# A change to a kernel

A Trainium2 kernel in raw Bass for eight cores. Each change is traced through the code before it is run; then its result is given, and at the end why.

## The inputs

From the reference program:

~~~python
kernel_name = 'mk_sandwich_d1_jaxref_1024_fff1e0'
def setup_inputs(seed: int = 0):
    np.random.seed(seed)
    _w = jnp.asarray
    def _L0_attn_setup():
        import jax, jax.numpy as jnp
        import numpy as np
        DIM_Q = 1024
        DIM_K = 1024
        DIM_V = 1024
        OUT_DIM = 1024
        B, N = (4, 2048)
        def _layer_norm(h, gamma, beta, eps=1e-05):
            mu = jnp.mean(h, axis=-1, keepdims=True)
            var = jnp.mean(jnp.square(h - mu), axis=-1, keepdims=True)
            return (h - mu) * jax.lax.rsqrt(var + eps) * gamma + beta
        key = jax.random.key(seed)
        ks = jax.random.split(key, 8)
        s_in = 1.0 / np.sqrt(DIM_Q)
        s_v = 1.0 / np.sqrt(DIM_V)
        return {'x': jax.random.normal(ks[0], (B, N, DIM_Q), dtype=jnp.float32), 'Wq': jax.random.normal(ks[1], (DIM_Q, DIM_K), dtype=jnp.float32) * s_in, 'Wk': jax.random.normal(ks[2], (DIM_Q, DIM_K), dtype=jnp.float32) * s_in, 'Wv': jax.random.normal(ks[3], (DIM_Q, DIM_V), dtype=jnp.float32) * s_in, 'Wfc': jax.random.normal(ks[4], (DIM_V, OUT_DIM), dtype=jnp.float32) * s_v, 'bfc': jax.random.normal(ks[5], (OUT_DIM,), dtype=jnp.float32) * 0.02, 'gamma': jnp.ones((DIM_V,), dtype=jnp.float32), 'beta': jnp.zeros((DIM_V,), dtype=jnp.float32)}
    _L0_attn_in = _L0_attn_setup()
    def _L0_ffn_setup():
        import jax, jax.numpy as jnp
        import numpy as np
        B, S, D = (8, 4096, 1024)
        E, R, K = (6, 16, 2)
        key = jax.random.key(seed)
        ks = jax.random.split(key, 9)
        sc = 0.02
        return {'x': jax.random.normal(ks[0], (B, S, D), jnp.float32), 'base_W': jax.random.normal(ks[1], (D, D), jnp.float32) * sc, 'base_b': jax.random.normal(ks[2], (D,), jnp.float32) * sc, 'shared_A': jax.random.normal(ks[3], (R, D), jnp.float32) * sc, 'shared_B': jax.random.normal(ks[4], (D, R), jnp.float32) * sc, 'routed_A': jax.random.normal(ks[5], (E, R, D), jnp.float32) * sc, 'routed_B': jax.random.normal(ks[6], (E, D, R), jnp.float32) * sc, 'router_W': jax.random.normal(ks[7], (E, D), jnp.float32) * sc, 'router_b': jax.random.normal(ks[8], (E,), jnp.float32) * sc}
    _L0_ffn_in = _L0_ffn_setup()
    _d = {
        "L0_attn_x": _L0_attn_in["x"],
        "L0_attn_Wq": _L0_attn_in["Wq"],
        "L0_attn_Wk": _L0_attn_in["Wk"],
        "L0_attn_Wv": _L0_attn_in["Wv"],
        "L0_attn_Wfc": _L0_attn_in["Wfc"],
        "L0_attn_bfc": _L0_attn_in["bfc"],
        "L0_attn_gamma": _L0_attn_in["gamma"],
        "L0_attn_beta": _L0_attn_in["beta"],
        "L0_ffn_base_W": _L0_ffn_in["base_W"],
        "L0_ffn_base_b": _L0_ffn_in["base_b"],
        "L0_ffn_shared_A": _L0_ffn_in["shared_A"],
        "L0_ffn_shared_B": _L0_ffn_in["shared_B"],
        "L0_ffn_routed_A": _L0_ffn_in["routed_A"],
        "L0_ffn_routed_B": _L0_ffn_in["routed_B"],
        "L0_ffn_router_W": _L0_ffn_in["router_W"],
        "L0_ffn_router_b": _L0_ffn_in["router_b"],
    }
    _x0 = _d["L0_attn_x"]
    _d["L0_attn_x"] = jax.random.normal(jax.random.fold_in(jax.random.key(seed), 1), (4, 8192, 1024), dtype=_x0.dtype)
    del _x0
    return _d
~~~

## The kernel

This version passes the check below. Parts that the changes do not touch are left out, as marked.

~~~python
import numpy as np
import concourse.bass as bass
import concourse.mybir as mybir
from concourse.bass_utils import run_bass_kernel_spmd
from contextlib import ExitStack
F32 = mybir.dt.float32
BF16 = mybir.dt.bfloat16
AF = mybir.ActivationFunctionType
ALU = mybir.AluOpType
AX = mybir.AxisListType
D = 1024
NCH = 8
SEQ = 8192
NBATCH = 4
NCORE = 8
GQ = 256
NG = 16
KT = 512
NKV = SEQ // KT
EPS = 1e-5
SCALE = 1.0 / 32.0
EXPB = -64.0
RING = 4
PTRING = 8
LAG = 2
XS = 3
XB = 3
NS = 118
NH = 113
ITEMS = []
for _c in range(NCH):
    ITEMS += [("wq", _c), ("wk", _c)]
ITEMS += [("x", t) for t in range(8)]
ITEMS += [("wv", c) for c in range(NCH)]
ITEMS += [("wf", c) for c in range(NCH)]
ITEMS += [("bw", c) for c in range(NCH)]
ITEMS += [("lb", 0)]
ITEMS += [("x", t) for t in range(8, 64)]
NTH = {it: n for n, it in enumerate(ITEMS)}
EPI = [["h0"], ["h1"], ["h2"], ["h3"], ["ss"], ["a0"], ["a1"], ["v0"], [],
       ["x0", "a2"], ["n0", "a3"], ["r0", "v1"], ["m0"], ["x1", "t0"],
       ["n1"], ["r1"], ["m1"], ["t1"], ["s"], ["gt"], [], ["w"], ["f0"],
       ["f1", "u0"], [], ["o0", "f2"], ["f3", "u1"], [], ["o1"]]
HELD = range(1, len(EPI) - EPI.index(["f0"]))
def kbs_of(g):
    kbs = list(range(g + 1))
    return kbs[::-1] if g % 2 == 1 else kbs
def diag(g, ms):
    return kbs_of(g)[ms // 4] == g
def half(g, ms):
    return diag(g, ms) and ms % 4 >= 2
def x_entries(tiles):
    n = len(tiles)
    out = []
    for k in range(n + 3):
        e = []
        for lag, st in ((3, "pt"), (2, "pb"), (1, "pr"), (0, "pa")):
            if 0 <= k - lag < n:
                e.append((st, 0, tiles[k - lag]))
        out.append(e)
    return out
def w_entries(items):
    n = len(items)
    out = []
    for k in range(n + 1):
        e = []
        if k >= 1:
            e.append(("wd", 0, items[k - 1]))
        if k < n:
            e.append(("ws", 0, items[k]))
        out.append(e)
    return out
def prep_of(g):
    nth = lambda k: [NTH[k, c] for c in range(NCH)]
    if g == 0:
        return (x_entries(list(range(4, 8))) + w_entries(nth("wv"))
                + w_entries(nth("wf")) + [[("cb", 0, 0)]])
    if g == 1:
        return (w_entries(nth("bw") + [NTH["lb", 0]])
                + x_entries(list(range(8, 12))))
    if g == 2:
        return x_entries(list(range(12, 20)))
    if g + 2 < NG:
        return x_entries(list(range(4 * g + 8, 4 * g + 12)))
    return []
def schedule():
    out = []
    for c in range(2 * NCH):
        out.append(("pc", 0, c))
    out.append(("A0", 0, 0))
    xe = x_entries(list(range(4)))
    for k in range(8):
        out.append(("A1", 0, k))
        if k < len(xe):
            out.extend(xe[k])
    out.append(("xh", 0, 0))
    for j in range(4):
        out.append(("q", 0, j))
    epi = []
    for g in range(NG):
        m_all = 4 * (g + 1)
        prep = prep_of(g)
        steps = list(range(0 if g == 0 else LAG, m_all))
        ne, npr = len(epi), len(prep)
        for n, ms in enumerate(steps):
            out.append(("S", g, ms))
            if ms >= 1 and diag(g, ms - 1):
                out.append(("mk", g, ms - 1))
            if ms >= LAG:
                out.append(("AV", g, ms - LAG))
            while epi and (ne - len(epi)) * len(steps) < ne * (n + 1):
                out.extend(epi.pop(0))
            held = epi and len(epi) in HELD
            while (prep and not held
                   and (npr - len(prep)) * len(steps) < npr * (n + 1)):
                out.extend(prep.pop(0))
        if diag(g, m_all - 1):
            out.append(("mk", g, m_all - 1))
        if g + 1 < NG:
            out.append(("xh", g + 1, 0))
            out.append(("q", g + 1, 0))
        out.append(("AV", g, m_all - 2))
        if g + 1 < NG:
            out.append(("q", g + 1, 1))
        out.append(("AV", g, m_all - 1))
        out.append(("rb", g, 0))
        out.append(("fin", g, 0))
        if g + 1 < NG:
            out.append(("q", g + 1, 2))
            out.append(("q", g + 1, 3))
            for ms in range(LAG):
                out.append(("S", g + 1, ms))
                if ms and diag(g + 1, ms - 1):
                    out.append(("mk", g + 1, ms - 1))
        epi = [[(s, g, 0) for s in turn] for turn in EPI]
    for turn in epi:
        out.extend(turn)
    return out
ORDER = schedule()
MBASE = [sum(4 * (k + 1) for k in range(g)) for g in range(NG)]
BANKS = ("S0", "S1", "O0", "O1", "O2", "O3", "E0", "E1")
A1_BANKS = ("S0", "S1", "O0", "O1", "O2", "O3", "S0", "S1")
ONE_E = ("q", "h0", "h1", "h2", "h3", "ss", "a0", "a1", "a2", "a3", "t0",
# ... lines 144 to 146 left out
    use, ebank, turn = {}, {}, 0
    for tag in ORDER:
        stage, g, ms = tag
# ... lines 150 to 159 left out
        elif stage in ONE_E:
# ... lines 161 to 169 left out
USE, EBANK = bank_uses()
def kv_loads():
    cache, used, count = {}, {}, [0] * RING
    loads, where = [], {}
    def slot(kb, future):
        for s, k in cache.items():
            if k == kb:
                return s
        if len(cache) < RING:
            s = len(cache)
        else:
            def nxt(k):
                return future.index(k) if k in future else 10 ** 9
            s = max(cache, key=lambda sl: nxt(cache[sl]))
        cache[s] = kb
        loads.append((kb, s, used.get(s, 0)))
        count[s] += 1
        return s
    for g in range(NG):
        kbs = kbs_of(g)
        slot_of = {kb: slot(kb, kbs) for kb in kbs[:RING - 1]}
        for ms in range(4 * (g + 1)):
            kbi, sbi = ms // 4, ms % 4
            if sbi == 0 and kbi + RING - 2 <= g:
                k2 = kbs[kbi + RING - 2]
                slot_of[k2] = slot(k2, kbs[max(0, kbi - 1):])
            s = slot_of[kbs[kbi]]
            where[g, ms] = (s, count[s])
            used[s] = MBASE[g] + ms + 1
    return loads, where
KV_LOADS, KV_AT = kv_loads()
MASKS = {}
for _tag in ORDER:
    if _tag[0] == "mk":
        MASKS[_tag[1], _tag[2]] = len(MASKS) + 1
def build():
    nc = bass.Bass("TRN2", target_bir_lowering=False,
# ... lines 207 to 209 left out
    def din(name, shape):
        dr[name] = nc.dram_tensor(name, shape, F32, kind="ExternalInput").ap()
# ... lines 212 to 223 left out
    out = nc.dram_tensor("out", [NG, 2, 128, D], F32,
                         kind="ExternalOutput").ap()
    kscr = nc.dram_tensor("kscr", [NKV, 128, NCH * KT], BF16,
                          kind="Internal").ap()
    vscr = nc.dram_tensor("vscr", [NKV, 128, 4 * D], BF16,
                          kind="Internal").ap()
    st = ExitStack()
    with st:
        def sb(name, shape, dt):
            return st.enter_context(nc.sbuf_tensor("s_" + name, shape, dt))
        def sem(name):
            return st.enter_context(nc.semaphore(name))
        psS = [st.enter_context(nc.psum_tensor(f"psS{b}", [128, 512], F32))
               for b in range(2)]
        psO = st.enter_context(nc.psum_tensor("psO", [128, 2048], F32))
        psE = st.enter_context(nc.psum_tensor("psE", [128, 1024], F32))
        wa = sb("wa", [128, NCH * D], BF16)
        wv = sb("wv", [128, NCH * D], BF16)
        wfc = sb("wfc", [128, NCH * D], BF16)
        bw = sb("bw", [128, NCH * D], BF16)
        ktile = sb("ktile", [128, RING * NCH * KT], BF16)
        vtile = sb("vtile", [128, RING * 4 * D], BF16)
        xh = sb("xh", [128, 2 * NCH * GQ], BF16)
        qp = sb("qp", [128, 2 * NCH * GQ], BF16)
        ptb = sb("ptb", [128, PTRING * GQ], BF16)
        acc = sb("acc", [128, 2 * GQ], F32)
        rinv = sb("rinv", [128, GQ], F32)
        tmp = sb("tmp", [128, 512], F32)
        xs = sb("xs", [128, XS * D], F32)
# ... lines 253 to 256 left out
        xk = sb("xk", [128, 2 * D], BF16)
        ks = sb("ks", [128, 2 * D], BF16)
# ... lines 259 to 262 left out
        lb = sb("lb", [128, D], BF16)
# ... lines 264 to 279 left out
        full = {b: sem(f"full_{b}") for b in BANKS}
        free = {b: sem(f"free_{b}") for b in BANKS}
        con = sem("consts")
        small_in = sem("small_in")
        bfc_in = sem("bfc_in")
# ... lines 285 to 291 left out
        prs_rdy = sem("prs_rdy")
        xk_rdy = sem("xk_rdy")
        ks_rdy = sem("ks_rdy")
        vst_out = [sem(f"vst_out{b}") for b in range(2)]
        kst_out = [sem(f"kst_out{b}") for b in range(2)]
        k_in = [sem(f"k_in{s}") for s in range(RING)]
        v_in = [sem(f"v_in{s}") for s in range(RING)]
        xh_in = [sem(f"xh_in{b}") for b in range(2)]
        xb_in = [sem(f"xb_in{b}") for b in range(XB)]
        mask_done = sem("mask_done")
        av_done = sem("av_done")
# ... lines 303 to 316 left out
        out_done = [sem(f"out_done{b}") for b in range(XB)]
        def bank_of(b):
            n = int(b[1])
            if b[0] == "S":
                return psS[n][:]
            return (psO if b[0] == "O" else psE)[:, n * 512:(n + 1) * 512]
        def pt_ap(m, lo=0):
            off = (m % PTRING) * GQ
            return ptb[:, off + lo:off + GQ]
        def xs_ap(n):
            return xs[:, (n % XS) * D:(n % XS + 1) * D]
        def xb_ap(g, qb):
            s = (2 * g + qb) % XB
            return xb[:, s * D:(s + 1) * D]
        def q_view(buf, g, c):
            o = (g % 2) * NCH * GQ
            return buf[:, o:o + NCH * GQ].rearrange(
                "p (s c q) -> p s c q", s=2, c=NCH)[:, :, c, :]
        def eb(tag):
            b = EBANK[tag]
            return psE[:, b * 512:(b + 1) * 512], f"E{b}"
        def after(tag, b):
            return USE[tag + (b,)] + 1
        with nc.Block() as block:
            @block.sync
            def _(e):
                seen = set()
                for kb, s, used in KV_LOADS:
                    if kb not in seen:
                        seen.add(kb)
                        for b in range(2):
                            e.wait_ge(kst_out[b], 16 * 2 * (kb + 1))
                            e.wait_ge(vst_out[b], 16 * 2 * (kb + 1))
                    if used:
                        e.wait_ge(av_done, used)
                    e.dma_start(
                        out=ktile[:, s * NCH * KT:(s + 1) * NCH * KT],
                        in_=kscr[kb]).then_inc(k_in[s], 16)
                    e.dma_start(
                        out=vtile[:, s * 4 * D:(s + 1) * 4 * D],
                        in_=vscr[kb]).then_inc(v_in[s], 16)
                for b in range(XB):
                    e.wait_ge(out_done[b], 16 * len(range(b, 2 * NG, XB)))
            @block.gpsimd
            def _(e):
                srcs = {"wq": "wqt", "wk": "wkt", "wv": "wv", "wf": "wfc",
                        "bw": "basewt", "x": "xkv"}
                def load(n):
                    if n >= len(ITEMS):
                        return
                    kind, c = ITEMS[n]
                    if n >= XS:
                        e.wait_ge(xs_free[n % XS], n // XS)
                    if kind == "lb":
                        e.dma_start(out=xs_ap(n)[0:NH, :],
                                    in_=dr["lb"]).then_inc(xs_in[n % XS], 16)
                    else:
                        e.dma_start(out=xs_ap(n),
                                    in_=dr[srcs[kind]][c]).then_inc(
                                        xs_in[n % XS], 16)
# ... lines 377 to 381 left out
                for o, i in ((wsm[:].rearrange("p (c o) -> p c o", o=NS),
# ... lines 383 to 387 left out
                             (rb12[:], dr["rb12"])):
                    e.dma_start(out=o, in_=i).then_inc(small_in, 16)
                for tag in ORDER:
                    stage, g, ms = tag
                    if stage in ("pc", "wd"):
                        load(ms + XS)
                    elif stage == "pb":
                        load(NTH["x", ms] + XS)
                        e.wait_ge(xk_rdy, ms + 1)
                        o = (ms % 2) * D
                        e.dma_start(
                            out=vscr[ms // 4][:, (ms % 4) * D:
                                              (ms % 4 + 1) * D],
                            in_=xk[:, o:o + D]).then_inc(vst_out[ms % 2],
                                                        16)
                    elif stage == "pt":
                        e.wait_ge(ks_rdy, ms + 1)
                        o = (ms % 2) * D
                        e.dma_start(
                            out=kscr[ms // 4][:, (ms % 4) * D:
                                              (ms % 4 + 1) * D],
                            in_=ks[:, o:o + D]).then_inc(kst_out[ms % 2],
                                                        16)
                    elif stage == "xh":
                        for b in range(2):
                            e.wait_ge(kst_out[b], 16 * 2 * (g + 1))
                        if g >= 2:
                            b = eb(("h3", g - 2, 0))[1]
                            e.wait_ge(full[b], after(("h3", g - 2, 0), b))
                        o = (g % 2) * NCH * GQ
                        e.dma_start(
                            out=xh[:, o:o + NCH * GQ].rearrange(
                                "p (s d) -> p s d", s=2),
                            in_=kscr[g].rearrange(
                                "p (s t d) -> p s t d", s=2, t=2)[:, :, 0, :],
                        ).then_inc(xh_in[g % 2], 16)
                    elif stage == "h0":
                        for qb in range(2):
                            n = 2 * g + qb
                            if n >= XB:
                                e.wait_ge(out_done[n % XB], 16 * (n // XB))
                            e.dma_start(out=xb_ap(g, qb),
                                        in_=dr["xq"][n]).then_inc(
# ... lines 431 to 437 left out
                for b in range(XB):
                    e.wait_ge(out_done[b], 16 * len(range(b, 2 * NG, XB)))
            @block.scalar
            def _(e):
                e.wait_ge(con, 1)
                for tag in ORDER:
# ... lines 444 to 486 left out
                    elif stage == "pr":
# ... lines 488 to 494 left out
                        if ms >= 2:
                            e.wait_ge(xk_rdy, ms - 1)
                        e.activation(out=sc_a[:, 2 + ms % 2:3 + ms % 2],
                                     in_=sc_a[:, 0:1], func=AF.Exp,
                                     scale=-0.5).then_inc(prs_rdy, 1)
                    elif stage == "pt":
                        bank, b = eb(tag)
                        e.wait_ge(full[b], after(tag, b))
                        if ms >= 2:
                            e.wait_ge(kst_out[ms % 2], 16 * (ms // 2))
                        o = (ms % 2) * D
                        e.activation(out=ks[:, o:o + D],
                                     in_=bank.bitcast(BF16),
                                     func=AF.Copy).then_inc(free[b], 1)
                        e.drain()
                        e.activation(out=sc_a[0:1, 30:31], in_=cst[0:1, 0:1],
                                     func=AF.Copy).then_inc(ks_rdy, 1)
                    elif stage == "q":
                        bank, b = eb(tag)
                        e.wait_ge(full[b], after(tag, b))
                        if g >= 2 and ms == 0:
                            e.wait_ge(av_done, MBASE[g - 1])
                        o = (g % 2) * NCH * GQ + ms * 512
                        e.activation(out=qp[:, o:o + 512], in_=bank,
# ... lines 519 to 634 left out
            def _(e):
# ... lines 636 to 640 left out
                e.memset(cbc[:], 0.0)
                e.drain()
                e.engine_nop().then_inc(con, 1)
                e.wait_ge(bfc_in, 16)
                e.wait_ge(small_in, 16 * 6)
                for tag in ORDER:
                    stage, g, ms = tag
                    if stage == "pc":
# ... lines 649 to 731 left out
                    elif stage == "pb":
                        n = NTH["x", ms]
                        o = (ms % 2) * 14
                        e.wait_ge(prs_rdy, ms + 1)
                        if ms >= 2:
                            e.wait_ge(vst_out[ms % 2], 16 * (ms // 2))
                            t2 = ("pt", 0, ms - 2)
                            b2 = eb(t2)[1]
                            e.wait_ge(full[b2], after(t2, b2))
                        e.tensor_scalar(
                            out=xk[:, (ms % 2) * D:(ms % 2 + 1) * D],
                            in0=xs_ap(n), scalar1=st_p[:, o + 12:o + 13],
                            scalar2=sc_a[:, 2 + ms % 2:3 + ms % 2],
                            op0=ALU.subtract, op1=ALU.mult).then_inc(
                                xs_free[n % XS], 1)
                        e.drain()
                        e.engine_nop().then_inc(xk_rdy, 1)
                    elif stage == "mk":
                        m = MBASE[g] + ms
                        b = f"S{m % 2}"
                        lo = 128 if ms % 4 >= 2 else 0
                        e.wait_ge(free[b], after(("S", g, ms), b))
                        pt = pt_ap(m)[:, lo:lo + 128]
                        e.tensor_mul(
                            out=pt, in0=pt,
                            in1=masks[:, (ms % 2) * 128:(ms % 2 + 1) * 128],
                        ).then_inc(mask_done, 1)
# ... lines 759 to 782 left out
                    elif stage == "fin":
                        e.drain()
                        e.wait_ge(av_done, MBASE[g] + 4 * (g + 1))
                        o = (g % 2) * NCH * GQ
                        y4 = xh[:, o:o + NCH * GQ].rearrange(
                            "p (s c q) -> p c s q", s=2, c=NCH)
                        for k in range(4):
                            if k:
                                e.drain()
                            e.tensor_mul(
# ... lines 793 to 795 left out
                                in1=rinv[:].unsqueeze(1).broadcast_to(
                                    [128, 2, GQ])).then_inc(free[f"O{k}"], 1)
                            e.drain()
                            y = y4[:, 2 * k:2 * k + 2]
# ... lines 800 to 804 left out
                    elif stage in ("a0", "a1", "a2", "a3"):
# ... lines 806 to 815 left out
                        e.scalar_tensor_tensor(
                            out=av[:, hh], in0=bank,
                            scalar=sc_a[:, 6 + qb:7 + qb], in1=cbc[:, hh],
                            op0=ALU.mult, op1=ALU.add).then_inc(free[b], 1)
                    elif stage in ("x0", "x1"):
                        qb = int(stage[1])
                        n = 2 * g + qb
                        e.wait_ge(ra_rdy, n + 1)
                        e.wait_ge(xb_in[n % XB], 16 * (n // XB + 1))
                        e.drain()
                        e.scalar_tensor_tensor(
                            out=xb_ap(g, qb), in0=av[:],
                            scalar=sc_a[:, 10 + qb:11 + qb], in1=xb_ap(g, qb),
                            op0=ALU.mult, op1=ALU.add).then_inc(x1_done, 1)
                    elif stage in ("n0", "n1"):
                        qb = int(stage[1])
# ... lines 832 to 920 left out
                    elif stage in ("o0", "o1"):
# ... lines 922 to 924 left out
                        for h in range(2):
# ... lines 926 to 928 left out
                            e.scalar_tensor_tensor(
                                out=x, in0=bank,
                                scalar=sc_a[:, 22 + qb:23 + qb], in1=x,
                                op0=ALU.mult, op1=ALU.add).then_inc(
                                    free[b], 1)
                            e.drain()
                            e.engine_nop().then_inc(out_rdy, 1)
            @block.tensor
            def _(e):
                def claim(tag, b):
                    if USE[tag + (b,)]:
                        e.wait_ge(free[b], USE[tag + (b,)])
                e.wait_ge(con, 1)
                e.wait_ge(small_in, 16 * 6)
                for tag in ORDER:
                    stage, g, ms = tag
                    if stage == "A0":
# ... lines 946 to 971 left out
                    elif stage == "cb":
                        e.wait_ge(wgt_rdy, 16)
                        for h in range(2):
                            b = f"E{h}"
                            claim(tag, b)
                            e.matmul(out=bank_of(b), lhsT=onesf[:],
                                     rhs=cbc[:, h * 512:(h + 1) * 512],
                                     start=True, stop=True).then_inc(
                                         full[b], 1)
                    elif stage == "pt":
                        bank, b = eb(tag)
                        e.wait_ge(xk_rdy, ms + 1)
                        claim(tag, b)
                        o = (ms % 2) * D
                        for c in range(NCH):
                            mm = e.transpose(
                                out=bank.bitcast(BF16)[
                                    :, c * 128:(c + 1) * 128],
                                in_=xk[:, o + c * 128:o + (c + 1) * 128],
                                identity=identb[:])
                        mm.then_inc(full[b], 1)
                    elif stage == "q":
                        bank, b = eb(tag)
                        if ms == 0:
                            e.wait_ge(xh_in[g % 2], 16 * (g // 2 + 1))
                            if g == 0:
                                for k in range(6, 8):
                                    b2 = A1_BANKS[k]
# ... lines 1000 to 1006 left out
                        for j in range(2):
                            for c in range(NCH):
                                o = c * D + (2 * ms + j) * 128
                                mm = e.matmul(
                                    out=bank[:, j * 256:(j + 1) * 256],
                                    lhsT=wa[:, o:o + 128],
                                    rhs=q_view(xh, g, c),
                                    start=c == 0, stop=c == NCH - 1)
                        mm.then_inc(full[b], 1)
                    elif stage == "S":
                        m = MBASE[g] + ms
                        b = f"S{m % 2}"
                        slot, nth = KV_AT[g, ms]
                        lo = 128 if half(g, ms) else 0
                        e.wait_ge(k_in[slot], 16 * nth)
                        if ms == 0:
                            for j in range(2, 4):
                                b2 = eb(("q", g, j))[1]
# ... lines 1025 to 1035 left out
                    elif stage == "AV":
                        m = MBASE[g] + ms
                        slot, nth = KV_AT[g, ms]
                        last = ms == 4 * (g + 1) - 1
                        lo = 128 if half(g, ms) else 0
                        e.wait_ge(v_in[slot], 16 * nth)
                        sb_ = f"S{m % 2}"
                        e.wait_ge(free[sb_], after(("S", g, ms), sb_))
                        if diag(g, ms):
# ... lines 1045 to 1056 left out
                    elif stage == "rb":
                        bank, b = eb(tag)
                        e.wait_ge(acc_done, MBASE[g] + 4 * (g + 1))
                        claim(tag, b)
                        e.matmul(out=bank[:, 0:256], lhsT=onesf[:],
                                 rhs=acc[:, (g % 2) * GQ:(g % 2 + 1) * GQ],
                                 start=True, stop=True).then_inc(full[b], 1)
                    elif stage in ("h0", "h1", "h2", "h3"):
                        i = int(stage[1])
# ... lines 1066 to 1070 left out
                        for j in range(2):
                            for c in range(NCH):
                                o = c * D + (2 * i + j) * 128
                                mm = e.matmul(
                                    out=bank[:, j * 256:(j + 1) * 256],
                                    lhsT=wv[:, o:o + 128],
                                    rhs=q_view(xh, g, c),
                                    start=c == 0, stop=c == NCH - 1)
                        mm.then_inc(full[b], 1)
                    elif stage == "ss":
# ... lines 1081 to 1147 left out
                    elif stage in ("f0", "f1", "f2", "f3"):
# ... lines 1149 to 1165 left out
                        e.matmul(out=bank,
                                 lhsT=whT[0:NH, qb * 128:(qb + 1) * 128],
                                 rhs=lb[0:NH, hh], start=False,
                                 stop=True).then_inc(full[b], 1)
    return nc
WN = {}
# ... lines 1172 to 1174 left out
def _layouts(inputs, core):
# ... lines 1176 to 1186 left out
        np.full((128, 128), float(p), dtype=np.float32)], axis=1)
# ... lines 1188 to 1191 left out
    return {
# ... lines 1193 to 1208 left out
        "rb12": f32(np.tile(f32(inputs["L0_ffn_router_b"]).reshape(1, 6),
# ... lines 1210 to 1213 left out
def kernel(**inputs):
    nc = build()
    in_maps = [_layouts(inputs, c) for c in range(NCORE)]
    res = run_bass_kernel_spmd(nc, in_maps, core_ids=list(range(NCORE)))
    outp = np.empty((NBATCH, SEQ // 128, 128, D), dtype=np.float32)
    for c in range(NCORE):
        b, p = c // 2, c % 2
        o = np.asarray(res.results[c]["out"]).reshape(NG * 2, 128, D)
        for g in range(NG):
            for u in range(2):
                outp[b, 4 * g + 2 * u + p] = o[2 * g + u]
    return outp.reshape(NBATCH, SEQ, D)
~~~

## The check

Each version is built for the chip and then run in the instruction-level simulator with its race detector on. The run must end, and the outputs must be finite and agree with the reference within bounds. A version can fail by a data race, a semaphore race, a deadlock, NaN or inf, wrong values, a read of memory that it has not written, or a refusal by the build. The simulator fills memory that was never written with NaN and refuses most reads of bytes that still belong to an earlier tile. The race detector takes semaphore waits and drains, with what follows from them, as order. Queue order serves between TensorE's matmuls and transposes, except in the row-tile case below; on another engine it does not order a compute instruction's write after an earlier compute instruction's read, whatever the distance. It also counts as data races, when nothing orders them, two engines on one PSUM bank and 32-partition quadrant, reads included; two matmuls from different row tiles of one tiling mode into one bank and quadrant; and two Pool instructions in which different Q7 cores both read or both write the same 16 partitions, the cores being counted from each operand's start partition. A wait on an engine's compute instruction covers its earlier compute instructions. Most reads of SBUF or PSUM bytes last written under another tensor's name are refused, padding included.

## Change 1, to the kernel above

~~~diff
--- before.py
+++ after.py
@@ -24,24 +24,26 @@
 PTRING = 8
 LAG = 2
 XS = 3
-XB = 3
+XB = 2
+YR = 3
+NDIR = 4
 NS = 118
 NH = 113
 ITEMS = []
 for _c in range(NCH):
     ITEMS += [("wq", _c), ("wk", _c)]
-ITEMS += [("x", t) for t in range(8)]
+ITEMS += [("x", t) for t in range(12)]
 ITEMS += [("wv", c) for c in range(NCH)]
 ITEMS += [("wf", c) for c in range(NCH)]
+ITEMS += [("x", t) for t in range(12, 16)]
 ITEMS += [("bw", c) for c in range(NCH)]
 ITEMS += [("lb", 0)]
-ITEMS += [("x", t) for t in range(8, 64)]
+ITEMS += [("x", t) for t in range(16, 64)]
 NTH = {it: n for n, it in enumerate(ITEMS)}
 EPI = [["h0"], ["h1"], ["h2"], ["h3"], ["ss"], ["a0"], ["a1"], ["v0"], [],
        ["x0", "a2"], ["n0", "a3"], ["r0", "v1"], ["m0"], ["x1", "t0"],
        ["n1"], ["r1"], ["m1"], ["t1"], ["s"], ["gt"], [], ["w"], ["f0"],
        ["f1", "u0"], [], ["o0", "f2"], ["f3", "u1"], [], ["o1"]]
-HELD = range(1, len(EPI) - EPI.index(["f0"]))
 def kbs_of(g):
     kbs = list(range(g + 1))
     return kbs[::-1] if g % 2 == 1 else kbs
@@ -72,17 +74,26 @@
     return out
 def prep_of(g):
     nth = lambda k: [NTH[k, c] for c in range(NCH)]
+    sb = lambda *k: x_entries([4 * i + j for i in k for j in range(4)])
     if g == 0:
-        return (x_entries(list(range(4, 8))) + w_entries(nth("wv"))
-                + w_entries(nth("wf")) + [[("cb", 0, 0)]])
+        return sb(1)
     if g == 1:
-        return (w_entries(nth("bw") + [NTH["lb", 0]])
-                + x_entries(list(range(8, 12))))
+        return sb(2) + w_entries(nth("wv"))
     if g == 2:
-        return x_entries(list(range(12, 20)))
+        return w_entries(nth("wf")) + sb(3)
+    if g == 3:
+        return w_entries(nth("bw") + [NTH["lb", 0]]) + sb(4)
+    if g == 4:
+        return sb(5, 6)
     if g + 2 < NG:
-        return x_entries(list(range(4 * g + 8, 4 * g + 12)))
+        return sb(g + 2)
     return []
+def turns_of(g, queued, steps):
+    if g < 2:
+        return 0
+    if g == 2:
+        return 5
+    return min(queued, max(len(EPI), steps))
 def schedule():
     out = []
     for c in range(2 * NCH):
@@ -97,27 +108,46 @@
     for j in range(4):
         out.append(("q", 0, j))
     epi = []
+    held = False
+    def turn():
+        nonlocal held
+        for stage, g, _ in epi.pop(0):
+            if stage == "a0" and g == 0:
+                out.append(("cb", 0, 0))
+            out.append((stage, g, 0))
+            if stage == "h3" and g + 3 < NG:
+                out.append(("xh", g + 3, 0))
+            if stage == "f0":
+                held = True
+            if stage == "o1":
+                held = False
     for g in range(NG):
         m_all = 4 * (g + 1)
         prep = prep_of(g)
         steps = list(range(0 if g == 0 else LAG, m_all))
-        ne, npr = len(epi), len(prep)
+        npr, ne = len(prep), turns_of(g, len(epi), len(steps))
+        done = 0
         for n, ms in enumerate(steps):
             out.append(("S", g, ms))
             if ms >= 1 and diag(g, ms - 1):
                 out.append(("mk", g, ms - 1))
             if ms >= LAG:
                 out.append(("AV", g, ms - LAG))
-            while epi and (ne - len(epi)) * len(steps) < ne * (n + 1):
-                out.extend(epi.pop(0))
-            held = epi and len(epi) in HELD
+            while done * len(steps) < ne * (n + 1):
+                turn()
+                done += 1
             while (prep and not held
                    and (npr - len(prep)) * len(steps) < npr * (n + 1)):
                 out.extend(prep.pop(0))
+        while held:
+            turn()
+        while prep:
+            out.extend(prep.pop(0))
+        if g < 2:
+            out.append(("xh", g + 1, 0))
         if diag(g, m_all - 1):
             out.append(("mk", g, m_all - 1))
         if g + 1 < NG:
-            out.append(("xh", g + 1, 0))
             out.append(("q", g + 1, 0))
         out.append(("AV", g, m_all - 2))
         if g + 1 < NG:
@@ -132,9 +162,9 @@
                 out.append(("S", g + 1, ms))
                 if ms and diag(g + 1, ms - 1):
                     out.append(("mk", g + 1, ms - 1))
-        epi = [[(s, g, 0) for s in turn] for turn in EPI]
-    for turn in epi:
-        out.extend(turn)
+        epi += [[(s, g, 0) for s in turn_] for turn_ in EPI]
+    while epi:
+        turn()
     return out
 ORDER = schedule()
 MBASE = [sum(4 * (k + 1) for k in range(g)) for g in range(NG)]
@@ -182,7 +212,10 @@
                 return future.index(k) if k in future else 10 ** 9
             s = max(cache, key=lambda sl: nxt(cache[sl]))
         cache[s] = kb
-        loads.append((kb, s, used.get(s, 0)))
+        if count[s]:
+            loads.append((kb, s, used[s]))
+        else:
+            assert kb == s < NDIR
         count[s] += 1
         return s
     for g in range(NG):
@@ -198,6 +231,16 @@
             used[s] = MBASE[g] + ms + 1
     return loads, where
 KV_LOADS, KV_AT = kv_loads()
+def kv_places():
+    av_at = {MBASE[g] + ms + 1: n for n, (st, g, ms) in enumerate(ORDER)
+             if st == "AV"}
+    pt_at = {ms: n for n, (st, g, ms) in enumerate(ORDER) if st == "pt"}
+    at, last = {}, 0
+    for kb, s, used in KV_LOADS:
+        last = max(last, av_at[used], pt_at[4 * kb + 3])
+        at.setdefault(last, []).append((kb, s, used))
+    return at
+KV_PLACES = kv_places()
 MASKS = {}
 for _tag in ORDER:
     if _tag[0] == "mk":
@@ -243,7 +286,7 @@
         bw = sb("bw", [128, NCH * D], BF16)
         ktile = sb("ktile", [128, RING * NCH * KT], BF16)
         vtile = sb("vtile", [128, RING * 4 * D], BF16)
-        xh = sb("xh", [128, 2 * NCH * GQ], BF16)
+        xh = sb("xh", [128, YR * NCH * GQ], BF16)
         qp = sb("qp", [128, 2 * NCH * GQ], BF16)
         ptb = sb("ptb", [128, PTRING * GQ], BF16)
         acc = sb("acc", [128, 2 * GQ], F32)
@@ -294,9 +337,10 @@
         ks_rdy = sem("ks_rdy")
         vst_out = [sem(f"vst_out{b}") for b in range(2)]
         kst_out = [sem(f"kst_out{b}") for b in range(2)]
+        dir_out = [sem(f"dir_out{b}") for b in range(NDIR)]
         k_in = [sem(f"k_in{s}") for s in range(RING)]
         v_in = [sem(f"v_in{s}") for s in range(RING)]
-        xh_in = [sem(f"xh_in{b}") for b in range(2)]
+        xh_in = [sem(f"xh_in{b}") for b in range(YR)]
         xb_in = [sem(f"xb_in{b}") for b in range(XB)]
         mask_done = sem("mask_done")
         av_done = sem("av_done")
@@ -328,9 +372,16 @@
         def xb_ap(g, qb):
             s = (2 * g + qb) % XB
             return xb[:, s * D:(s + 1) * D]
-        def q_view(buf, g, c):
-            o = (g % 2) * NCH * GQ
-            return buf[:, o:o + NCH * GQ].rearrange(
+        def xh_tile(t):
+            if t // 4 < NDIR:
+                return vtile[:, t * D:(t + 1) * D]
+            return xk[:, (t % 2) * D:(t % 2 + 1) * D]
+        def q_view(g, c, direct=False):
+            if direct:
+                return ktile[:, g * NCH * KT:(g + 1) * NCH * KT].rearrange(
+                    "p (s t c q) -> p s t c q", s=2, t=2, c=NCH)[:, :, 0, c, :]
+            o = (g % YR) * NCH * GQ
+            return xh[:, o:o + NCH * GQ].rearrange(
                 "p (s c q) -> p s c q", s=2, c=NCH)[:, :, c, :]
         def eb(tag):
             b = EBANK[tag]
@@ -341,22 +392,53 @@
             @block.sync
             def _(e):
                 seen = set()
-                for kb, s, used in KV_LOADS:
-                    if kb not in seen:
-                        seen.add(kb)
-                        for b in range(2):
-                            e.wait_ge(kst_out[b], 16 * 2 * (kb + 1))
-                            e.wait_ge(vst_out[b], 16 * 2 * (kb + 1))
-                    if used:
+                for n, (stage, g, ms) in enumerate(ORDER):
+                    sbk = ms // 4
+                    cols = slice((ms % 4) * D, (ms % 4 + 1) * D)
+                    ring = slice((ms % 2) * D, (ms % 2 + 1) * D)
+                    if stage == "pb" and sbk >= NDIR:
+                        e.wait_ge(xk_rdy, ms + 1)
+                        e.dma_start(out=vscr[sbk][:, cols],
+                                    in_=xk[:, ring]).then_inc(
+                                        vst_out[ms % 2], 16)
+                    elif stage == "pt" and sbk >= NDIR:
+                        e.wait_ge(ks_rdy, ms + 1)
+                        e.dma_start(out=kscr[sbk][:, cols],
+                                    in_=ks[:, ring]).then_inc(
+                                        kst_out[ms % 2], 16)
+                    elif stage == "pt" and ms % 4 == 3:
+                        e.wait_ge(xk_rdy, ms + 1)
+                        e.dma_start(
+                            out=vscr[sbk],
+                            in_=vtile[:, sbk * 4 * D:(sbk + 1) * 4 * D],
+                        ).then_inc(dir_out[sbk], 16)
+                        e.wait_ge(ks_rdy, ms + 1)
+                        e.dma_start(
+                            out=kscr[sbk],
+                            in_=ktile[:, sbk * NCH * KT:(sbk + 1) * NCH * KT],
+                        ).then_inc(dir_out[sbk], 16)
+                    for kb, s, used in KV_PLACES.get(n, ()):
+                        if kb not in seen:
+                            seen.add(kb)
+                            if kb < NDIR:
+                                e.wait_ge(dir_out[kb], 32)
+                            else:
+                                nst = 16 * 2 * (kb + 1 - NDIR)
+                                for b in range(2):
+                                    e.wait_ge(kst_out[b], nst)
+                                    e.wait_ge(vst_out[b], nst)
+                        if s not in seen:
+                            e.wait_ge(dir_out[s], 32)
                         e.wait_ge(av_done, used)
-                    e.dma_start(
-                        out=ktile[:, s * NCH * KT:(s + 1) * NCH * KT],
-                        in_=kscr[kb]).then_inc(k_in[s], 16)
-                    e.dma_start(
-                        out=vtile[:, s * 4 * D:(s + 1) * 4 * D],
-                        in_=vscr[kb]).then_inc(v_in[s], 16)
-                for b in range(XB):
-                    e.wait_ge(out_done[b], 16 * len(range(b, 2 * NG, XB)))
+                        e.dma_start(
+                            out=ktile[:, s * NCH * KT:(s + 1) * NCH * KT],
+                            in_=kscr[kb]).then_inc(k_in[s], 16)
+                        e.dma_start(
+                            out=vtile[:, s * 4 * D:(s + 1) * 4 * D],
+                            in_=vscr[kb]).then_inc(v_in[s], 16)
+                for b in range(2):
+                    e.wait_ge(kst_out[b], 16 * 2 * (NKV - NDIR))
+                    e.wait_ge(vst_out[b], 16 * 2 * (NKV - NDIR))
             @block.gpsimd
             def _(e):
                 srcs = {"wq": "wqt", "wk": "wkt", "wv": "wv", "wf": "wfc",
@@ -393,34 +475,25 @@
                         load(ms + XS)
                     elif stage == "pb":
                         load(NTH["x", ms] + XS)
-                        e.wait_ge(xk_rdy, ms + 1)
-                        o = (ms % 2) * D
-                        e.dma_start(
-                            out=vscr[ms // 4][:, (ms % 4) * D:
-                                              (ms % 4 + 1) * D],
-                            in_=xk[:, o:o + D]).then_inc(vst_out[ms % 2],
-                                                        16)
-                    elif stage == "pt":
-                        e.wait_ge(ks_rdy, ms + 1)
-                        o = (ms % 2) * D
-                        e.dma_start(
-                            out=kscr[ms // 4][:, (ms % 4) * D:
-                                              (ms % 4 + 1) * D],
-                            in_=ks[:, o:o + D]).then_inc(kst_out[ms % 2],
-                                                        16)
                     elif stage == "xh":
-                        for b in range(2):
-                            e.wait_ge(kst_out[b], 16 * 2 * (g + 1))
-                        if g >= 2:
-                            b = eb(("h3", g - 2, 0))[1]
-                            e.wait_ge(full[b], after(("h3", g - 2, 0), b))
-                        o = (g % 2) * NCH * GQ
+                        if g >= YR:
+                            b = eb(("h3", g - YR, 0))[1]
+                            e.wait_ge(full[b], after(("h3", g - YR, 0), b))
+                        o = (g % YR) * NCH * GQ
+                        if g < NDIR:
+                            e.wait_ge(ks_rdy, 4 * g + 3)
+                            src = ktile[:, g * NCH * KT:(g + 1) * NCH * KT]
+                        else:
+                            for b in range(2):
+                                e.wait_ge(kst_out[b],
+                                          16 * 2 * (g + 1 - NDIR))
+                            src = kscr[g]
                         e.dma_start(
                             out=xh[:, o:o + NCH * GQ].rearrange(
                                 "p (s d) -> p s d", s=2),
-                            in_=kscr[g].rearrange(
+                            in_=src.rearrange(
                                 "p (s t d) -> p s t d", s=2, t=2)[:, :, 0, :],
-                        ).then_inc(xh_in[g % 2], 16)
+                        ).then_inc(xh_in[g % YR], 16)
                     elif stage == "h0":
                         for qb in range(2):
                             n = 2 * g + qb
@@ -500,10 +573,14 @@
                     elif stage == "pt":
                         bank, b = eb(tag)
                         e.wait_ge(full[b], after(tag, b))
-                        if ms >= 2:
-                            e.wait_ge(kst_out[ms % 2], 16 * (ms // 2))
-                        o = (ms % 2) * D
-                        e.activation(out=ks[:, o:o + D],
+                        if ms // 4 < NDIR:
+                            dst = ktile[:, ms * D:(ms + 1) * D]
+                        else:
+                            if ms >= 4 * NDIR + 2:
+                                e.wait_ge(kst_out[ms % 2],
+                                          16 * ((ms - 4 * NDIR) // 2))
+                            dst = ks[:, (ms % 2) * D:(ms % 2 + 1) * D]
+                        e.activation(out=dst,
                                      in_=bank.bitcast(BF16),
                                      func=AF.Copy).then_inc(free[b], 1)
                         e.drain()
@@ -641,8 +718,6 @@
                 e.memset(cbc[:], 0.0)
                 e.drain()
                 e.engine_nop().then_inc(con, 1)
-                e.wait_ge(bfc_in, 16)
-                e.wait_ge(small_in, 16 * 6)
                 for tag in ORDER:
                     stage, g, ms = tag
                     if stage == "pc":
@@ -733,13 +808,14 @@
                         n = NTH["x", ms]
                         o = (ms % 2) * 14
                         e.wait_ge(prs_rdy, ms + 1)
-                        if ms >= 2:
-                            e.wait_ge(vst_out[ms % 2], 16 * (ms // 2))
+                        if ms >= 4 * NDIR + 2:
+                            e.wait_ge(vst_out[ms % 2],
+                                      16 * ((ms - 4 * NDIR) // 2))
                             t2 = ("pt", 0, ms - 2)
                             b2 = eb(t2)[1]
                             e.wait_ge(full[b2], after(t2, b2))
                         e.tensor_scalar(
-                            out=xk[:, (ms % 2) * D:(ms % 2 + 1) * D],
+                            out=xh_tile(ms),
                             in0=xs_ap(n), scalar1=st_p[:, o + 12:o + 13],
                             scalar2=sc_a[:, 2 + ms % 2:3 + ms % 2],
                             op0=ALU.subtract, op1=ALU.mult).then_inc(
@@ -750,6 +826,9 @@
                         m = MBASE[g] + ms
                         b = f"S{m % 2}"
                         lo = 128 if ms % 4 >= 2 else 0
+                        if m == 0:
+                            e.wait_ge(small_in, 16 * 6)
+                            e.wait_ge(bfc_in, 16)
                         e.wait_ge(free[b], after(("S", g, ms), b))
                         pt = pt_ap(m)[:, lo:lo + 128]
                         e.tensor_mul(
@@ -783,7 +862,8 @@
                     elif stage == "fin":
                         e.drain()
                         e.wait_ge(av_done, MBASE[g] + 4 * (g + 1))
-                        o = (g % 2) * NCH * GQ
+                        e.wait_ge(xh_in[g % YR], 16 * (g // YR + 1))
+                        o = (g % YR) * NCH * GQ
                         y4 = xh[:, o:o + NCH * GQ].rearrange(
                             "p (s c q) -> p c s q", s=2, c=NCH)
                         for k in range(4):
@@ -939,7 +1019,6 @@
                     if USE[tag + (b,)]:
                         e.wait_ge(free[b], USE[tag + (b,)])
                 e.wait_ge(con, 1)
-                e.wait_ge(small_in, 16 * 6)
                 for tag in ORDER:
                     stage, g, ms = tag
                     if stage == "A0":
@@ -980,20 +1059,25 @@
                                          full[b], 1)
                     elif stage == "pt":
                         bank, b = eb(tag)
+                        if ms == 0:
+                            e.wait_ge(small_in, 16 * 6)
                         e.wait_ge(xk_rdy, ms + 1)
                         claim(tag, b)
-                        o = (ms % 2) * D
+                        x = xh_tile(ms)
                         for c in range(NCH):
                             mm = e.transpose(
                                 out=bank.bitcast(BF16)[
                                     :, c * 128:(c + 1) * 128],
-                                in_=xk[:, o + c * 128:o + (c + 1) * 128],
+                                in_=x[:, c * 128:(c + 1) * 128],
                                 identity=identb[:])
                         mm.then_inc(full[b], 1)
                     elif stage == "q":
                         bank, b = eb(tag)
                         if ms == 0:
-                            e.wait_ge(xh_in[g % 2], 16 * (g // 2 + 1))
+                            if g < NDIR:
+                                e.wait_ge(ks_rdy, 4 * g + 3)
+                            else:
+                                e.wait_ge(xh_in[g % YR], 16 * (g // YR + 1))
                             if g == 0:
                                 for k in range(6, 8):
                                     b2 = A1_BANKS[k]
@@ -1010,7 +1094,7 @@
                                 mm = e.matmul(
                                     out=bank[:, j * 256:(j + 1) * 256],
                                     lhsT=wa[:, o:o + 128],
-                                    rhs=q_view(xh, g, c),
+                                    rhs=q_view(g, c, g < NDIR),
                                     start=c == 0, stop=c == NCH - 1)
                         mm.then_inc(full[b], 1)
                     elif stage == "S":
@@ -1018,7 +1102,10 @@
                         b = f"S{m % 2}"
                         slot, nth = KV_AT[g, ms]
                         lo = 128 if half(g, ms) else 0
-                        e.wait_ge(k_in[slot], 16 * nth)
+                        if nth == 1:
+                            e.wait_ge(ks_rdy, 4 * slot + ms % 4 + 1)
+                        else:
+                            e.wait_ge(k_in[slot], 16 * (nth - 1))
                         if ms == 0:
                             for j in range(2, 4):
                                 b2 = eb(("q", g, j))[1]
@@ -1038,7 +1125,10 @@
                         slot, nth = KV_AT[g, ms]
                         last = ms == 4 * (g + 1) - 1
                         lo = 128 if half(g, ms) else 0
-                        e.wait_ge(v_in[slot], 16 * nth)
+                        if nth == 1:
+                            e.wait_ge(xk_rdy, 4 * slot + ms % 4 + 1)
+                        else:
+                            e.wait_ge(v_in[slot], 16 * (nth - 1))
                         sb_ = f"S{m % 2}"
                         e.wait_ge(free[sb_], after(("S", g, ms), sb_))
                         if diag(g, ms):
@@ -1074,7 +1164,7 @@
                                 mm = e.matmul(
                                     out=bank[:, j * 256:(j + 1) * 256],
                                     lhsT=wv[:, o:o + 128],
-                                    rhs=q_view(xh, g, c),
+                                    rhs=q_view(g, c),
                                     start=c == 0, stop=c == NCH - 1)
                         mm.then_inc(full[b], 1)
                     elif stage == "ss":
~~~

### Trace

1. The hunks in diff order:
- Constants: XB 3→2 (`xb` ring), new YR=3 and NDIR=4. ITEMS puts x0–x11 before the weights and x12–x15 between `wf` and `bw`. HELD goes.
- `prep_of`: work for groups 0–4 is moved. `turns_of` is new.
- `schedule`: epilogues queue across groups in `epi`. `turn()` emits `xh` of group g+3 after `h3` of g, and `cb` before `a0`. `xh` 1 and 2 follow a flush of the prep.
- `kv_loads`: first fills drop out. `kv_places` fixes where the Sync queue issues the reloads.
- Buffers: `xh` has three slots. `dir_out` is a new semaphore list and `xh_in` grows to three.
- `xh_tile`, `q_view`: tiles 0–15 live in `vtile`/`ktile` directly.
- Sync queue: takes the stores of `xk`/`ks`, plus block stores for blocks 0–3.
- Pool queue: stores go; `xh` copies from `ktile` for g<4 after `ks_rdy` 4g+3.
- Scalar `pt` and Vector `pb`: destinations and waits change. Waits on `small_in`/`bfc_in` move later; `fin` waits on `xh_in`.
- TensorE: `pt`, `q`, `S`, `AV` and `h*` take the direct buffers, with `ks_rdy`/`xk_rdy` waits on first use.

2. Item numbers. `wq`/`wk` take 0–15, x0–x11 take 16–27, `wv` 28–35, `wf` 36–43, x12–x15 44–47, `bw` 48–55, `lb` 56, x16 is 57. The load calls shown run at `pc` and `wd` (`load(ms + XS)`) and at `pb` (`load(NTH["x", ms] + XS)`). Consumption in prep follows the same sequence: x0–3, x4–7, x8–11, wv, wf, x12–15, bw, lb, x16 on. The load ring is consistent: item n waits for item n-3 to be freed.

3. First direct trips. Tile 0: `pb` writes `vtile[:, 0:1024]`, `xk_rdy` reaches 1, the transposes wait `xk_rdy` 1, and Scalar writes `ktile[:, 0:1024]`, drains, and raises `ks_rdy`. For S(0,0), slot 0 and nth 1, the wait is `ks_rdy` ≥ 1; for AV(0,0) it is `xk_rdy` ≥ 1. Direct q for g=0 takes `t=0` of s=0 and s=1, which are tiles 0 and 2, and waits `ks_rdy` 3. Each read has its writer's wait.

4. First slots. Does `assert kb == s < NDIR` hold? g=0 puts kb 0 in slot 0. g=1 has kbs [1,0]; kb 1 is new and gets slot 1. g=2 and g=3 put kb 2 in slot 2 and kb 3 in slot 3. At g=4, kb 4 evicts kb 0 at kbi=2 with future [1,2,3,4], `used[0]` = MBASE[4]+4 = 44. It holds.

5. Reload of slot 0 against the `xh` DMA copies that read `ktile`. The Sync queue waits `dir_out[0]` 32 and `av_done` 44. AV of group 4 needs the O banks, which `fin` of group 3 frees after `e.wait_ge(xh_in[g % YR], 16 * (g // YR + 1))`. The O-bank claim sits in the omitted part of `AV`, so that link rests partly on an unseen line; the printed `fin` line supplies the DMA completion.

6. Now the position of `xh` 3. It is emitted by `turn()` right after `h3` of group 0. `turns_of` gives 0 for g=0 and 1, and 5 for g=2, so these turns are h0, h1, h2, h3, ss of group 0, spread over g=2's steps `range(2, 12)`, ten of them. The loop is `while done * len(steps) < ne * (n + 1)`:
- n=0: 0<5, h0.
- n=2: 10<15, h1.
- n=4: 20<25, h2.
- n=6: 30<35, h3, then `("xh", 3, 0)`.

7. Prep of g=2 is `w_entries(nth("wf")) + sb(3)`: 9 entries plus 4+3=7, 16 in all. Within a step it comes after the turns. By the end of n=5 the condition is popped·10 < 16·6=96, so 10 entries are out: all 9 weight entries and the first x entry, `pa` 12. At n=6 `xh` 3 comes before any further entry. Thus `pb` 12 (x entry k=2) stands after `xh` 3 in ORDER. `held` is False here and shifts nothing.

8. What does the Pool queue do at `xh` 3? With g=3 ≥ YR it waits for `full` of h3 of group 0, which TensorE can give. Then, 3 < NDIR: `e.wait_ge(ks_rdy, 4 * g + 3)`, value 15. `ks_rdy` rises once per `pt`, so 15 needs `pt` of tile 14.

9. Which loads has the Pool queue issued by then? `wd` of 41, 42, 43 call load(44), load(45), load(46), which are x12, x13, x14. Load 47, x15, is called only at `pb` 12: NTH["x",12]+3 = 47. By step 7 that is behind `xh` 3 on the same queue, and the Pool queue waits in program order at `wait_ge`.

10. Could tile 14 finish without x15? The x entries for tiles 12–15:
- k=2: pb 12, pr 13, pa 14.
- k=3: pt 12, pb 13, pr 14, pa 15.
- k=4: pt 13, pb 14, pr 15.
- k=5: pt 14, pb 15.
`pa` 15 precedes `pb` 14 and `pt` 14. The body of `pa` is left out, but it is the first stage of a tile, and `pb`, which reads `xs_ap(n)`, waits only for `prs_rdy`; the wait on the x load must therefore lie in `pa` or `pr`. If `pa` runs on Vector, which holds `st_p`, Vector stops at `pa` 15 before `pb` 14. If it runs on Scalar, Scalar stops before `pt` 13 and 14. If the load wait were in `pr` 15 on Scalar, that also precedes `pt` 14. In every placement `ks_rdy` stays below 15.

11. Does anything break the cycle? Item 47 is loaded only by the Pool queue, and `ks_rdy` is raised only by Scalar `pt`. Cycle: Pool at `ks_rdy` 15 → `pt` 14 → tile 15's first stage → load 47 → behind Pool's wait. It depends on program order alone, so every schedule meets it.

12. The other new `xh` places. `xh` 1 and 2 follow `while prep: out.extend(prep.pop(0))`, so their tiles' loads are already issued. `xh` 4 falls at n=13 of g=3 (28th turn: 27·14=378 < 29·14). By n=12 16 of 17 entries are out and only `pt` 19 remains; it needs no further Pool work, and Sync stores it, so it closes. Only `xh` 3 stands ahead of a load that its own wait needs.

13. Moved `small_in` waits: TensorE waits before `pt` 0 and Vector before the first mask. Whether `pc`, `A0` or `A1` reads one of those small tensors lies in omitted lines. `xk` at tiles 16 and 17 has no wait, but no earlier tile wrote or read `xk` under NDIR=4; tile 18 waits 16 on `vst_out`, matching the first Sync store. `ks` counts likewise: (18-16)//2=1.

14. Weighing: the direct buffers and store counts close as far as printed. The Pool queue's wait at `xh` 3 is certain and comes in group 2, before any reload of `ktile` (group 4). The forecast is a deadlock: Pool waits for tile 14's `ks_rdy` while the x15 load, which engines need before tile 14 completes, sits behind that wait.

Verdict before the run: it deadlocks (chance of passing: 3 in 100).

### Result

The version deadlocked.

~~~text
DeadlockException: Deadlock detected!
simulate(): machine quiescent with 5 timeline(s) still parked — deadlock:
  Core 0: DVE waits for PL, PL waits for ACT, ACT waits for DVE.
  Core 0: DVE is stuck at I-5722 (EventSemaphore, just before kernel.py:801): xs_in2 (Sem121) is 240 and must be >= 256. PL I-679 (DMACopy, kernel.py:456) would add 16, but comes 3 instructions after I-676, where PL is stuck; 19 more instructions would add to it.
  Core 0: PL is stuck at I-676 (EventSemaphore, just before kernel.py:491): ks_rdy (Sem132) is 14 and must be >= 15. ACT I-1335 (Activation, kernel.py:587) would add 1, but comes 9 instructions after I-1326, where ACT is stuck; 49 more instructions would add to it.
  Core 0: ACT is stuck at I-1326 (EventSemaphore, just before kernel.py:564): pst_rdy (Sem129) is 15 and must be >= 16. DVE I-5727 (BNStatsAggregate, kernel.py:805) would add 1, but comes 5 instructions after I-5722, where DVE is stuck; 48 more instructions would add to it.
  Core 0: SP is stuck at I-58 (EventSemaphore, just before kernel.py:411): xk_rdy (Sem131) is 14 and must be >= 16. DVE I-5736 (ISA, kernel.py:824) would add 1, but comes 14 instructions after I-5722, where DVE is stuck; 49 more instructions would add to it.
  Core 0: PE is stuck at I-10809 (EventSemaphore, just before kernel.py:1068): xk_rdy (Sem131) is 14 and must be >= 15. DVE I-5736 (ISA, kernel.py:824) would add 1, but comes 14 instructions after I-5722, where DVE is stuck; 49 more instructions would add to it.
~~~

## Trying a fix

Steps 8 to 11 found it: PL I-676 waits for `ks_rdy` 15 at 14, ahead of I-679, whose load lifts `xs_in2` to 256. Step 12 misses `xh` 14 and 15, likewise before `pb` 56 and 60. A repair must place each copy after its block's last `pt`.

~~~diff
--- before.py
+++ after.py
@@ -116,5 +116,5 @@
                 out.append(("cb", 0, 0))
             out.append((stage, g, 0))
-            if stage == "h3" and g + 3 < NG:
+            if stage == "h3" and ("pt", 0, 4 * g + 15) in out:
                 out.append(("xh", g + 3, 0))
             if stage == "f0":
@@ -144,5 +144,5 @@
         while prep:
             out.extend(prep.pop(0))
-        if g < 2:
+        if g + 1 < NG and ("xh", g + 1, 0) not in out:
             out.append(("xh", g + 1, 0))
         if diag(g, m_all - 1):
~~~

An early `xh` now needs its block's last `pt` in `out`; the others follow a prep flush, just before their `q`. By then `h3` of group g-2 is also out, even in groups 2 and 3, where it falls among the last turns popped. All fifteen later copies remain, each once and in slot order. The remaining risk is a second fault hidden by the deadlock, chiefly in the moved `small_in` waits or in left-out waits that assumed the old epilogue distance. Chance of passing: 66 in 100.

The patched version passed the check.

The run confirms the order as patched (not run on a chip), though neither hunk was tested alone. The patch cures the fault. "must place each copy after its block's last `pt`" is too strong: behind `pb` 12, `xh` 3 would already clear load 47. It gives up the early place of `xh` 3, 4, 13, 14 and 15. `xh` 13 stood only ahead of `pb` 55, which loads no item of its own block.

## Why change 1 failed

The rule comes from the code and the message: an engine passes its waits in program order, so a wait on Pool holds every load behind it. Before the change `xh` of group g+1 stood at the end of group g, behind that group's prep entries. A chip would hang too (not run); the hang-debugging page of the Trainium skill names unsatisfiable semaphore waits as a cause.

The trace in hindsight. The forecast was right. Steps 6 to 11 decided it and hold when recounted.

Step 1 has two slips, which the forecast did not use. `h0` to `h3` do not take the direct buffers: their hunk passes `rhs=q_view(g, c)`, so they still read `xh`. And x0–x11 stand before `wv`, `wf` and `bw` but after `wq` and `wk`, as step 2 has it.

Step 12's count for `xh` 4 holds: 27·14 = 378 exceeds 29·13 = 377, so it falls at n=13 with only `pt` 19 left. Its last sentence, that only `xh` 3 stands ahead of a load its wait needs, is false. From group 7 on there are more than 29 steps, so the queued epilogues catch up.
- Group 12 spreads 37 turns over 50 steps. `h3` of group 11 is the 12th, at n=14 (11·50 = 550 < 37·15 = 555), when 2 of 7 prep entries are out. `xh` 14 so stands before `pb` 56, which loads x59.
- Group 13 spreads 29 turns over 54 steps. `h3` of group 12 is the fourth, at n=5 (3·54 = 162 < 29·6 = 174), with 1 entry out. `xh` 15 stands before `pb` 60, which loads x63.

Each would have closed the same cycle later. The run stopped at `xh` 3 and could not show them; the patched version moves both.

Step 10 rested on the left-out bodies of `pa` and `pr`, and covered each placement. The result settles it: DVE waits for `xs_in2`, so the load wait is on Vector. Steps 5 and 13 also rested partly on unseen lines. The pass of the patched version, which leaves those waits as they were, answers those doubts as far as the check goes.

To carry over. When a wait is moved to an earlier place on a queue that also issues loads, list the loads that stand behind it in program order and check that none feeds the work that must raise the awaited semaphore. Here the count to compare was the last item loaded (46) against the item the wait depends on (47). Where a schedule spreads work by a ratio, repeat the comparison for every group, since the places drift.
